# A change to a kernel

A Trainium2 kernel in raw Bass. Each change is traced through the code before it is run; then its result is given, and at the end why.

## The inputs

The reference program's inputs, by name, type and shape:

~~~text
x: float32 [32, 96, 48, 48]
L0_conv_in_proj_w: float32 [96, 96]
L0_conv_in_proj_b: float32 [96]
L0_conv_skip_w: float32 [1, 1, 5]
L0_conv_skip_b: float32 [1]
L0_conv_conv2d_w: float32 [96, 1, 3, 3]
L0_conv_conv2d_b: float32 [96]
L0_conv_local_w: float32 [96, 1, 3, 3]
L0_conv_local_b: float32 [96]
L0_conv_bn_gamma: float32 [96]
L0_conv_bn_beta: float32 [96]
L0_conv_x_proj_w: float32 [2, 38, 96]
L0_conv_dt_projs_w: float32 [2, 96, 6]
L0_conv_dt_projs_b: float32 [2, 96]
L0_conv_A_logs: float32 [192, 16]
L0_conv_Ds: float32 [192]
L0_conv_norm_gamma: float32 [96]
L0_conv_norm_beta: float32 [96]
L0_conv_out_proj_w: float32 [96, 96]
L0_conv_out_proj_b: float32 [96]
L0_ffn_W1: float32 [384, 96]
L0_ffn_b1: float32 [384]
L0_ffn_W2: float32 [96, 384]
L0_ffn_b2: float32 [96]
L1_conv_weight: float32 [96, 96, 3, 3]
L1_conv_bias: float32 [96]
L1_conv_offset_w: float32 [18, 96, 3, 3]
L1_conv_offset_b: float32 [18]
L1_conv_mask_w: float32 [9, 96, 3, 3]
L1_conv_mask_b: float32 [9]
L1_ffn_W1: float32 [384, 96]
L1_ffn_b1: float32 [384]
L1_ffn_W2: float32 [96, 384]
L1_ffn_b2: float32 [96]
~~~

## The kernel

This version passes the check below. Parts that the changes do not touch are left out, as marked.

~~~python
import numpy as np
import concourse.bass as bass
from concourse import mybir
from contextlib import ExitStack
F32 = mybir.dt.float32
BF16 = mybir.dt.bfloat16
F16 = mybir.dt.float16
FP8 = mybir.dt.float8e5
I32 = mybir.dt.int32
ALU = mybir.AluOpType
ACT = mybir.ActivationFunctionType
AX = mybir.AxisListType
IMAGES, C, H, W = 32, 96, 48, 48
L = H * W
PH, PW = H + 2, W + 2
CH = 8 * W
NCH = L // CH
P = 128
NT = L // P
K, N, DTR = 2, 16, 6
SC = 2 * CH
NSC = L // SC
HID = 4 * C
NHID = HID // P
TAPS = 9
CENTRE = (H // 2) * W + W // 2
MAGIC = 1.5 * 2.0 ** 23
# ... lines 28 to 35 stand in the diff
    c["centring"] = (np.eye(C) - 1.0 / C).astype(np.float32)
    c["mean"] = np.full((C, C), 1.0 / C, np.float32)
    c["ones"] = np.ones((P, P), np.float32)
    j, i = np.meshgrid(np.arange(P), np.arange(P), indexing="ij")
    c["before"] = (j < i).astype(np.float32)
# ... lines 41 to 60 left out
def build_program(nc, I, out, B=IMAGES):
    with ExitStack() as top:
        def sbt(ctx, name, shape, dt=F32):
            return ctx.enter_context(nc.sbuf_tensor(name, shape, dt))
        def sems(ctx, *names):
            got = {n: ctx.enter_context(nc.semaphore(n)) for n in names}
            return got
        ps = top.enter_context(nc.psum_tensor("ps", [P, 8, 512], F32))
        sorted_dram = nc.dram_tensor("sorted_rows", [L, C], F32, kind="Internal").ap()
        yrows_dram = nc.dram_tensor("scan_rows", [L, C], F32, kind="Internal").ap()
# ... lines 71 to 77 stand in the diff
        mean = sb("mean", [C, C])
        eps6 = sb("eps6", [P, 1])
# ... lines 80 to 95 left out
        first = lambda name, shape, dt=F32: sbt(early, name, shape, dt)
# ... lines 97 to 103 left out
        before = first("before", [P, P])
# ... lines 105 to 112 left out
        def clear(own, dma_sems):
            nc.all_engine_barrier()
            with nc.Block() as block:
                @block.sync
                def _(sp):
                    for s in own[0::4]:
                        sp.sem_clear(s)
                @block.tensor
                def _(pe):
                    for s in own[1::4]:
                        pe.sem_clear(s)
                @block.scalar
                def _(act):
                    for s in own[2::4]:
                        act.sem_clear(s)
                @block.vector
                def _(dve):
                    for s in own[3::4]:
                        dve.sem_clear(s)
                @block.gpsimd
                def _(pool):
                    for s in dma_sems:
                        pool.dma_reset(range(s.num, s.num + 1))
                        pool.sem_clear(s)
            nc.all_engine_barrier()
        with ExitStack() as ctx:
# ... lines 139 to 158 left out
            with nc.Block() as block:
                @block.sync
                def _(sp):
# ... lines 162 to 167 left out
                def _(pe):
# ... lines 169 to 177 left out
                def _(act):
# ... lines 179 to 196 left out
                def _(dve):
# ... lines 198 to 207 left out
                    for k in range(5):
                        dve.wait_ge(S["w_band"], k + 1)
                        dve.scalar_tensor_tensor(out=band[:], in0=shifts[:, k, :], scalar=skip_w[:, k:k + 1],
                                                 in1=band[:], op0=ALU.mult, op1=ALU.add).then_inc(S["w_band"], 1)
                    dve.tensor_tensor(col["ds"], col["ds0"], col["ds1"], ALU.add)
                    dve.tensor_scalar(col["n_g"], col["n_g"], -0.5 / C, None, ALU.mult)
# ... lines 214 to 220 left out
            nc.all_engine_barrier()
        with ExitStack() as loop:
# ... lines 223 to 229 stand in the diff
                     *[f"s_dtr{g}" for g in range(CG)], *[f"s_dxr{g}" for g in range(CG)],
                     *[f"s_crep{i}" for i in range(CRING)],
# ... lines 232 to 235 left out
            own = [s for s in S.values() if s not in dma]
            weights = dict(ident=ident, centring=centring, mean=mean, ones=ones, before=before, w_conv=w_conv,
                           w_local=w_local, w_bc=w_bc, w_dt=w_dt, pick=pick, sel=sel, col=col, a_neg=a_neg, eps5=eps5,
                           eps6=eps6, zsum=zsum, stats=stats)
            dram = dict(x=I["x"], sorted=sorted_dram, yrows=yrows_dram, local=local_dram,
                        mamba=mamba_dram, c=c_dram)
            with ExitStack() as ctx:
                F = sems(top, "f_border")
                with nc.Block() as block:
                    @block.sync
                    def _(sp):
# ... lines 247 to 249 left out
                    def _(dve):
# ... lines 251 to 268 left out
        with ExitStack() as ctx:
# ... lines 270 to 276 left out
            with nc.Block() as block:
                @block.vector
                def _(dve):
# ... lines 280 to 298 left out
                def _(act):
# ... lines 300 to 306 left out
                def _(pe):
                    pe.wait_ge(S["m_mean"], 1)
                    pe.matmul(ps[0:C, 0, 0:B], band[:], zsum[:], start=True, stop=True).then_inc(S["m_z"], 1)
            nc.all_engine_barrier()
        early.close()
        with ExitStack() as loop:
# ... lines 313 to 325 left out
            got = [S[f"p_got{i}"] for i in range(GRING)]
            own = [s for s in S.values() if s not in got]
            with ExitStack() as ctx:
                Z = sems(top, "z_set", "z_done")
                zero_rows = sbt(ctx, "zero_rows", [PH, CORNERS * C])
                with nc.Block() as block:
                    @block.vector
                    def _(dve):
                        dve.memset(w_off[:], 0.0).then_inc(Z["z_set"], 1)
                        dve.memset(off_bias[:], 0.0).then_inc(Z["z_set"], 1)
                        dve.memset(zero_rows[:], 0.0).then_inc(Z["z_set"], 1)
# ... lines 337 to 339 left out
                    def _(sp):
                        sp.wait_ge(Z["z_set"], 3)
                        for table in tables:
                            for r in range(PH):
                                sp.dma_start(table[r * PW:(r + 1) * PW], zero_rows[:]).then_inc(Z["z_done"], 16)
                        sp.dma_start(M["base"][:, 0].rearrange("p a b -> p (a b)"), I["base_y"]).then_inc(Z["z_done"], 16)
                        sp.dma_start(M["base"][:, 1].rearrange("p a b -> p (a b)"), I["base_x"]).then_inc(Z["z_done"], 16)
                        sp.dma_start(flat(w_def), I["w_def"]).then_inc(Z["z_done"], 16)
                        sp.dma_start(w_off[:, :, 0:3 * TAPS],
                                     I["w_off"].rearrange("c (k o) -> c k o", o=3 * TAPS)).then_inc(Z["z_done"], 16)
# ... lines 350 to 371 stand in the diff
ROUND = NG * CG
STEPS = Q * ROUND
# ... lines 374 to 378 left out
E_GATHER = 5
GATHERS = 2
# ... lines 381 to 383 left out
O_REP = O_DIST + 9
O_CMP = 26
O_RANK = O_CMP + NT + 1
SCATTERS = 2
# ... lines 388 to 398 left out
def pass_one_memory(sbt, ctx):
    b = lambda name, shape, dt=F32: sbt(ctx, name, shape, dt)
# ... lines 401 to 407 stand in the diff
        rank_o=b("rank_o", [P, NT], I32), rank_s=b("rank_s", [P, NT], I32), rank_e=b("rank_e", [P, NT], I32),
        xs=b("xs", [C, L]), y=b("y", [C, L]),
        mag=b("mag", [C, SC]), one_e=b("one_e", [C, SC]), rel=b("rel", [C, SC]), rest=b("rest", [C, SC]),
        bq=b("bq", [C, 2, SC], BF16), cq=b("cq", [2 * N, SC]),
        dtr=b("dtr", [P, 2, CG, SC]), dxr=b("dxr", [P, 2, CG, SC]), crep=b("crep", [P, CRING, SC]),
        decay=b("decay", [P, 3, SC]), h=b("h", [P, HR, SC]), hc=b("hc", [P, HC, SC]), carry=b("carry", [P, 2, ROUND]))
def pass_one(nc, ps, S, M, Wt, dram, e_image, s_image, o_image, n_image):
    E, Sc, O, Nx = e_image is not None, s_image is not None, o_image is not None, n_image is not None
    TPC = CH // P
    TPS = SC // P
    BY, BS, BV = 0, 6, 7
    col, ident = Wt["col"], Wt["ident"]
    x, xn, xpad, sim, rows, unit = (M[n] for n in ("x", "xn", "xpad", "sim", "rows", "unit"))
    inv, newton, squares = (M["work"][:, i, :] for i in range(3))
    eout = (M["eout"][:], M["work"][:, 0:2, :].rearrange("p a b -> p (a b)"))
# ... lines 423 to 431 left out
    def wide(first, parts, n=SC):
# ... lines 433 to 446 left out
        return sum(kept(w) for w in range(s + 1))
    rounds = [q for q in range(1, Q) if Sc] + [Q] * O
    def before(q):
# ... lines 450 to 459 left out
        for kind, at in (("back", back_at), ("eback", eback_at), ("seq", seq_at), ("dt", dt_at), ("bc", bc_at)):
# ... lines 461 to 465 left out
    def wait_free(pe, key):
        if use[key] < 2:
            return
        kind, i = order_of_use[use[key] - 2]
        pe.wait_ge(S[{"dt": "s_relu", "bc": "s_r1", "step": "s_scanned", "back": "s_yrows", "eback": "e_out",
                      "seq": "s_xs"}[kind]], before(i) + 1 if kind in ("dt", "bc") else i + 1)
    def sub_chunk(u, start, length, count=NCH):
        v = u - start
        return (v // length, v % length) if 0 <= v < length * count else (None, None)
    with nc.Block() as block:
        @block.sync
        def _(sp):
# ... lines 478 to 482 left out
            def spread_steps(q):
# ... lines 484 to 487 left out
                sp.wait_ge(S["s_dtx"], before(q) + 1)
                spread(q, mag, dxr, "s_dxr")
            def spread_c(g):
                q = g // NG
                if q >= 1:
                    sp.wait_ge(S["s_cstored"], 16 * (before(q) + 1))
                if g >= CRING:
                    sp.wait_ge(S["s_weighted"], CG * (g - CRING + 1))
                for j in range(NG):
                    n = NG * (g % NG) + j
                    sp.dma_start(crep[j * GS:(j + 1) * GS, g % CRING, :],
                                 dram["c"][q % 2, n:n + 1, :].partition_broadcast(GS)).then_inc(S[f"s_crep{g % CRING}"], 16)
            def store_c(q):
                sp.wait_ge(S["s_cq"], before(q) + 1)
                if Sc and q >= 2:
                    sp.wait_ge(S["s_weighted"], ROUND * (q - 1))
                sp.dma_start(dram["c"][q % 2], cq[N:2 * N, :]).then_inc(S["s_cstored"], 16)
# ... lines 505 to 515 left out
            for s in range(STEPS):
# ... lines 517 to 524 left out
                if Nx and s == LOAD_X:
                    if O:
                        sp.wait_ge(S["o_turned"], NCH)
                        sp.wait_ge(S["o_centre"], 1)
                    sp.dma_start(x[:], dram["x"][n_image]).then_inc(S["n_x"], 16)
# ... lines 530 to 535 stand in the diff
            if E:
                sp.wait_ge(S["e_saved0"], 32)
                sp.wait_ge(S["e_saved1"], 16)
            if O:
                sp.wait_ge(S["o_stored"], 16 * NCH)
# ... lines 541 to 545 left out
        def _(pe):
# ... lines 547 to 603 left out
            def normalise(s):
# ... lines 605 to 616 left out
                if c is not None and part == 1:
                    pe.wait_ge(S["n_sq"], c + 1)
                    pe.matmul(ps[0:C, BS, 0:CH], Wt["mean"][:], squares, start=True, stop=True).then_inc(S["n_var"], 1)
                c, part = sub_chunk(s, CONV, 3)
                if c is not None:
                    if part == 0:
                        pe.wait_ge(S["n_xn"], min(c + 2, NCH))
                        if c >= 1:
                            pe.wait_ge(S["n_silu"], c)
                        elif O:
                            pe.wait_ge(S["o_local"], NCH)
# ... lines 628 to 633 left out
            def order(s):
# ... lines 635 to 641 left out
                if s == O_DIST:
                    pe.wait_ge(S["o_rows"], NCH)
                    pe.matmul(ps[:, BS, 0:C], x[:, CENTRE:CENTRE + 1].to_broadcast([C, P]), ident[0:C, 0:C], start=True,
                              stop=True).then_inc(S["o_centre"], 1)
                c, _ = sub_chunk(s, O_REP, 1)
                if c is not None:
                    if c == 0:
                        pe.wait_ge(S["o_dist"], 1)
                    else:
                        pe.wait_ge(S["o_sim"], c)
                    for t in range(TPC):
                        m = pe.transpose(ps[:, BS, t * P:(t + 1) * P],
                                         M["dist"][:, TPC * c + t:TPC * c + t + 1].to_broadcast([P, P]), ident[:])
                    m.then_inc(S["o_rep"], 1)
                t, _ = sub_chunk(s, O_CMP + 1, 1, NT)
                if t is not None:
# ... lines 658 to 663 stand in the diff
                        m = pe.matmul(ps[:, BS, b:b + 1], M["cmp"][:, t % 2, b * P:(b + 1) * P], M["one"][:],
                                      start=False, stop=False, skip_group_check=True)
                    m.then_inc(S["o_ranked"], 1)
            def local_conv(s):
                c, part = sub_chunk(s, LOCAL, LPARTS)
                if c is not None and part < LPARTS - 1:
                    if part == 0 and c >= 1:
                        pe.wait_ge(S["o_local"], c)
                    for t in range(LTAPS * part, min(LTAPS * part + LTAPS, TAPS)):
                        m = pe.matmul(ps[0:C, BV, 0:CH], Wt["w_local"][:, t, :],
                                      xpad[:, 8 * c + t // 3:8 * c + t // 3 + 8, t % 3:t % 3 + W],
                                      start=(t == 0), stop=(t == TAPS - 1))
                    if part == LPARTS - 2:
                        m.then_inc(S["o_lconv"], 1)
# ... lines 678 to 701 left out
        def _(act):
# ... lines 703 to 795 left out
            def order(s):
# ... lines 797 to 815 left out
                c, _ = sub_chunk(s, O_REP, 1)
# ... lines 817 to 889 left out
        def _(dve):
# ... lines 891 to 909 left out
            def recurrence(v):
# ... lines 911 to 918 left out
                first = 0.0
                if q % NSC:
                    dve.wait_ge(S["s_carried"], kept_until(v - ROUND))
                    first = carry[:, (q - 1) % 2, v % ROUND:v % ROUND + 1]
# ... lines 923 to 925 left out
            def take_sum(q):
# ... lines 927 to 933 left out
                else:
                    dve.wait_ge(S["s_y"], q)
                    dve.tensor_tensor(y[:, part], y[:, part], wide(BY, C), ALU.add).then_inc(S["s_y"], 1)
# ... lines 937 to 941 left out
            def normalise(s):
                c, part = sub_chunk(s, NORM, 3)
                if c is not None and part == 2:
# ... lines 945 to 951 left out
                    dve.scalar_tensor_tensor(out=centred, in0=centred, scalar=-0.5,
                                             in1=var.rearrange("p (r x) -> p r x", x=W), op0=ALU.mult,
                                             op1=ALU.mult, accum_out=M["zpart"][:, c:c + 1]).then_inc(S["n_xn"], 1)
                if s == NORM + 3 * NCH + 1:
                    dve.wait_ge(S["n_xn"], NCH)
                    dve.tensor_reduce(Wt["zsum"][:, bass.ds(n_image, 1)], M["zpart"][:], AX.X, ALU.add)
            def order(s):
                rlen, flag, dist = M["rlen"], M["flag"], M["dist"]
                length, apart = ps[:, BS, CH:CH + NT + 1], ps[:, BS, CH + P // 2:CH + P // 2 + NT]
                across = lambda ap: ap.unsqueeze(2).to_broadcast([P, ap.shape[1], C])
                if s == O_DIST + 2:
                    dve.wait_ge(S["o_rowsq"], 1)
                    dve.tensor_reduce(rlen[:], unit[:], AX.X, ALU.add).then_inc(S["o_len"], 1)
                if s == O_DIST + 4:
# ... lines 966 to 969 left out
                    step(dve.tensor_tensor(unit[:], rows[:], across(length), ALU.mult))
# ... lines 971 to 974 left out
                if s == O_DIST + 7:
                    dve.wait_ge(S["o_diffsq"], 1)
                    step(dve.tensor_reduce(apart, unit[:, 0:NT, :], AX.X, ALU.add))
                if s == O_DIST + 8:
                    step(dve.tensor_tensor(apart, apart, flag[:, 0:NT], ALU.add))
                    step(dve.tensor_scalar(flag[:, CEN_TILE:], flag[:, CEN_TILE:], -1.0, 1.0, ALU.mult, ALU.add))
# ... lines 981 to 989 stand in the diff
                        if E:
# ... lines 991 to 1000 stand in the diff
                    dve.tensor_copy(M["rank_s"][:], M["rank_o"][:]).then_inc(S["o_rank"], 1)
            def local_conv(s):
                c, part = sub_chunk(s, LOCAL + LPARTS, LPARTS)
                if c is not None and part == 1:
                    dve.wait_ge(S["o_local"], c + 1)
                    dve.bn_stats(Wt["stats"][:, bass.ds(o_image * NCH + c, 1), :].rearrange("p a b -> p (a b)"),
                                 M["local"][:, c % 2, :]).then_inc(S["o_stats"], 1)
            def end(s):
                n = s - E_NORM
                var_y, inv_y, sq_y, root_y = (M[name] for name in ("var_y", "inv_y", "sq_y", "root_y"))
                if n == 1:
                    dve.wait_ge(S["e_sq"], 1)
                    dve.tensor_reduce(var_y[:], unit[:, 0:NT, :], AX.X, ALU.add).then_inc(S["e_var"], 1)
                if n == 3:
# ... lines 1015 to 1017 left out
                    dve.scalar_tensor_tensor(out=root_y[:], in0=root_y[:], scalar=-3.0 * C, in1=inv_y[:],
                                             op0=ALU.add, op1=ALU.mult).then_inc(S["e_inv"], 1)
# ... lines 1020 to 1045 left out
        def _(pool):
            def softplus(q):
                pool.wait_ge(S["s_log"], before(q) + 1)
                pool.wait_ge(S["s_err"], before(q) + 1)
                pool.tensor_tensor(mag[:], one_e[:], mag[:], ALU.subtract).then_inc(S["s_soft"], 1)
            def step_sizes(q):
                pool.wait_ge(S["s_relu"], before(q) + 1)
                pool.wait_ge(S["s_soft"], before(q) + 1)
                pool.tensor_tensor(rel[:], rel[:], mag[:], ALU.add).then_inc(S["s_sum"], 1)
            def step_inputs(q):
                pool.wait_ge(S["s_sum"], before(q) + 1)
                pool.tensor_tensor(mag[:], rel[:], xs[:, span(q)], ALU.mult).then_inc(S["s_dtx"], 1)
            def remainder_low(q):
                pool.wait_ge(S["s_mid"], before(q) + 1)
                pool.tensor_tensor(rest[:], rest[:], bq[:, q % 2, :], ALU.subtract).then_inc(S["s_r2"], 1)
            def order(s):
                g, _ = sub_chunk(s, O_RANK + 1, 1, NT // SCATTERS)
                if g is not None:
                    if g == 0:
                        pool.wait_ge(S["o_rank"], 1)
                        pool.wait_ge(S["o_rows"], NCH)
# ... lines 1067 to 1072 stand in the diff
                    pool.wait_ge(S["n_silu"], c + 1)
                    if O and c == 0:
                        pool.wait_ge(S["o_lconv"], NCH)
                    pool.tensor_copy(xpad[:, 1 + 8 * c:9 + 8 * c, 1:1 + W],
                                     x[:, chunk(c)].rearrange("p (r x) -> p r x", x=W))
            def gather(s):
                g, _ = sub_chunk(s, E_GATHER, 1, NT // GATHERS)
                if g is not None:
                    if g == 0:
                        pool.wait_ge(S["s_ystored"], 16)
                    for t in range(GATHERS * g, GATHERS * (g + 1)):
                        pool.indirect_dma_start(ended[:, t, :], None, dram["yrows"],
# ... lines 1085 to 1090 stand in the diff
                        pool.wait_ge(S[f"s_crep{g % CRING}"], 16 * NG * (g // CRING + 1))
                    pool.wait_ge(S["s_scanned"], s + 1)
                    if s >= HC:
                        pool.wait_ge(S["s_added"], s - HC + 1)
                    pool.tensor_tensor(hc[:, s % HC, :], h[:, s % HR, :], crep[:, g % CRING, :],
                                       ALU.mult).then_inc(S["s_weighted"], 1)
# ... lines 1097 to 1115 left out
TILES = CH // P
# ... lines 1117 to 1122 left out
def pass_two_memory(sbt, ctx):
    b = lambda name, shape, dt=F32: sbt(ctx, name, shape, dt)
    return dict(
        x2=[b("x2_0", [C, L]), b("x2_1", [C, L])], x_t=b("x_t", [C, L]), local=b("local_t", [C, L]),
        mix=b("mix", [C, L]), wg=b("wg", [C, C]), xn=b("xn2", [C, PH, PW]), xflat=b("xflat", [C, CH]),
# ... lines 1128 to 1132 left out
        base=b("base", [P, 2, NT, TAPS]), pos=b("pos", [P, 2, NT, TAPS]), fl=b("fl", [P, 2, NT, TAPS]),
        up=b("up", [P, 2, NT, TAPS]), wlow=b("wlow", [P, 2, NT, TAPS]), sig=b("sig", [P, NT, TAPS]),
# ... lines 1135 to 1143 stand in the diff
    h16, r16, hq, y16, z16 = M["h16"], M["r16"], M["hq"], M["y16"], M["z16"]
    LASTP = NCH - 1
    PERIODS = NCH * stages
    places = [(u // PERIOD, u % PERIOD) for u in range(PERIODS * PERIOD)]
    def of_c(w):
        k, p = divmod(w, NCH)
        r, c = (k + 1, p + 1) if p < LASTP else (k + 2, 0)
        return (r, c) if has(r) else None
    def of_d(w):
# ... lines 1153 to 1176 stand in the diff
    def indexed(r, second):
        events = [(k, part) for k in range(stages) for part in ((k, True), (k + 1, False)) if has(part[0])]
# ... lines 1179 to 1185 stand in the diff
    for w in range(PERIODS):
        turns += [("c", w)] * (of_c(w) is not None) + [("e", w)] * (of_e(w) is not None)
    turn = {x: i for i, x in enumerate(turns)}
    KIND = {"c": 0, "e": 1}
    def turn_before(kind, w):
        past = [turn[kind, v] + 1 for v in range(w) if (kind, v) in turn]
        return past[-1] if past else 0
    done = [0]
    def positions(dve, first, last, idx, wts, splits):
# ... lines 1195 to 1213 left out
        dve.tensor_scalar(idx[:, r], up[:, 0], float(PW + 1), None, ALU.add).then_inc(S["p_idx"], 1)
# ... lines 1215 to 1218 left out
        for a in range(2):
            dve.tensor_tensor(wts[:, r, :, 2 * a], up[:, a], wlow[:, 1], ALU.mult)
            dve.tensor_tensor(wts[:, r, :, 2 * a + 1], up[:, a], pos[:, 1], ALU.mult)
    with nc.Block() as block:
        @block.sync
        def _(sp):
            outs = stored = 0
            for w in range(PERIODS):
                c, d, f, n = of_c(w), of_d(w), of_f(w), next_one(w)
                if w % NCH == LASTP - 1 and n is not None:
                    if c is not None:
                        sp.wait_ge(S["p_mix"], nth(of_c, w) + 1)
                    sp.dma_start(M["local"][:], dram["local"][image(n)]).then_inc(S["p_local"], 16)
# ... lines 1232 to 1246 stand in the diff
                                y0 = 8 * d[1] + r + 1 - a
                                dst = view[y0:y0 + 2 * ROWT - 1:2, 1 - b:1 - b + W, 2 * a + b, :]
                                sp.dma_start(dst.rearrange("t x c -> x t c"),
# ... lines 1250 to 1255 stand in the diff
                    sp.dma_start(M["x_t"][:], dram["x"][image(n)]).then_inc(S["p_x"], 16)
            if outs:
                sp.wait_ge(S["p_out"], 16 * outs)
# ... lines 1259 to 1261 left out
        def _(pool):
            for g in issued:
                r, t = of_tile(g)
                if g - GRING >= -1 and of_tile(g - GRING) is not None:
                    pool.wait_ge(S["p_tturn"], 3 * (turned_before(g - GRING + 1) + 1))
                if t == 0:
                    pool.wait_ge(S["p_idx"], indexed(r, False))
                    pool.wait_ge(S["p_store"], 8 * 16 * nth(of_d, NCH * r))
# ... lines 1270 to 1276 stand in the diff
                tiles = [g for g in issued if slot(g) == i]
                if tiles:
                    pool.wait_ge(S[f"p_got{i}"], 16 * TAPS * len(tiles))
        @block.tensor
        def _(pe):
            def turn_samples(t, part):
                n = 3 * turned_before(t) + part
                if t >= 1:
                    pe.wait_ge(S["p_prod"], 2 * nth(of_tile, t - 1) + min(part, 1) + 1)
# ... lines 1286 to 1291 left out
            def convolve(w):
                pe.wait_ge(S["p_cols"], 3 * (turned_before(TILES * w) + 1))
                if nth(of_e, w):
                    pe.wait_ge(S["p_xq3"], nth(of_e, w))
                if of_d(w) is not None:
                    pe.wait_ge(S["p_row"], nth(of_d, w) + 1)
# ... lines 1298 to 1303 left out
            def norm(n, ready, count, src, bank):
                pe.wait_ge(S[ready], count)
                pe.matmul(ps[0:C, bank, 0:CH], Wt["centring"][:], src, start=True, stop=True).then_inc(S["p_ctr" + n], 1)
            def variance(n, c, sq, *before):
                pe.wait_ge(S["p_sq" + n], c + 1)
                for name, count in before:
                    if count > 0:
                        pe.wait_ge(S[name], count)
                pe.matmul(ps[0:C, BV, 0:CH], Wt["mean"][:], sq[:], start=True, stop=True).then_inc(S["p_var" + n], 1)
# ... lines 1313 to 1329 left out
            for w, u in places:
# ... lines 1331 to 1409 left out
                if u == 10 and c is not None:
                    if q is not None:
                        pe.wait_ge(S["p_offs"], nq + 1)
                    norm("2", "p_x2", nc_ + 1, x2[side(c[0])][:, part(c[1])], BM)
# ... lines 1414 to 1416 left out
        def _(act):
            act.preload_act_table_set("natural_log_exp_and_others")
            def columns(t, third):
# ... lines 1420 to 1426 stand in the diff
                act.activation(M["cols"][:, e % 2, 4 * third:4 * third + k, (v % TILES) * P:(v % TILES + 1) * P],
                               ps[0:C, BT + n % 2, 0:k * P].rearrange("p (a b) -> p a b", b=P),
# ... lines 1429 to 1444 left out
            def quantized(kind, w):
                act.wait_ge(S["p_bias"], turn[kind, w] + 1)
# ... lines 1447 to 1510 left out
        def _(dve):
# ... lines 1512 to 1536 left out
            def add_corner(g, half, q):
# ... lines 1538 to 1541 left out
                k0, k1, rows, _ = corners(g, half)
# ... lines 1543 to 1552 left out
                dve.scalar_tensor_tensor(out=M["x3"][:, part(c)], in0=ps[0:C, BN, 0:CH], scalar=col["def_b"],
                                         in1=x2[side(r)][:, part(c)], op0=ALU.add, op1=ALU.add).then_inc(S["p_x3"], 1)
# ... lines 1555 to 1658 left out
def kernel(**inputs):
# ... lines 1660 to 1663 left out
    I = {k: nc.dram_tensor(f"in_{k}", v.shape, mybir.dt.from_np(v.dtype), kind="ExternalInput").ap()
# ... lines 1665 to 1669 left out
~~~

## The check

Each version is built for the chip and then run in the instruction-level simulator with its race detector on. The run must end, and the outputs must be finite and agree with the reference within bounds. A version can fail by a data race, a semaphore race, a deadlock, NaN or inf, wrong values, a read of memory that it has not written, or a refusal by the build. The simulator fills memory that was never written with NaN and refuses most reads of bytes that still belong to an earlier tile. The race detector takes semaphore waits and drains, with what follows from them, as order. Queue order serves between TensorE's matmuls and transposes, except in the row-tile case below; on another engine it does not order a compute instruction's write after an earlier compute instruction's read, whatever the distance. It also counts as data races, when nothing orders them, two engines on one PSUM bank and 32-partition quadrant, reads included; two matmuls from different row tiles of one tiling mode into one bank and quadrant; and two Pool instructions in which different Q7 cores both read or both write the same 16 partitions, the cores being counted from each operand's start partition. A wait on an engine's compute instruction covers its earlier compute instructions. Most reads of SBUF or PSUM bytes last written under another tensor's name are refused, padding included.

## Change 1, to the kernel above

~~~diff
--- before.py
+++ after.py
@@ -28,8 +28,8 @@
 LOG_MAX = 78.28
 GRING = 4
 AHEAD = 2
-TOGETHER = 4
 CORNERS = 4
+TABLES = 3
 def shape_constants():
     c = {}
     c["ident"] = np.eye(P, dtype=np.float32)
@@ -71,7 +71,7 @@
         local_dram = nc.dram_tensor("local_all", [B, C, L], F32, kind="Internal").ap()
         c_dram = nc.dram_tensor("c_rows", [2, N, SC], F32, kind="Internal").ap()
         mamba_dram = nc.dram_tensor("mamba_all", [B, C, L], F32, kind="Internal").ap()
-        tables = [nc.dram_tensor(f"corners_{i}", [PH * PW, CORNERS * C], F32, kind="Internal").ap() for i in range(2)]
+        tables = [nc.dram_tensor(f"corners_{i}", [PH * PW, CORNERS * C], F32, kind="Internal").ap() for i in range(TABLES)]
         sb = lambda name, shape, dt=F32: sbt(top, name, shape, dt)
         ident = sb("ident", [P, P])
         centring = sb("centring", [C, C])
@@ -223,7 +223,7 @@
             M = pass_one_memory(sbt, loop)
             S = sems(loop, "n_x", "n_ctr", "n_sq", "n_var", "n_inv", "n_xn", "n_conv", "n_silu", "a_step", "v_step",
                      "o_turned", "o_rows", "o_centre", "o_rowsq", "o_len", "o_root", "o_diff",
-                     "o_diffsq", "o_dist", "o_rep", "o_sim", "o_cmp", "o_ranked", "o_lconv", "o_local", "o_stats",
+                     "o_diffsq", "o_dist", "o_rep", "o_sim", "o_cmp", "o_tie", "o_same", "o_ranked", "o_lconv", "o_local", "o_stats",
                      "o_stored", "o_rank", "o_scatter",
                      "s_rows", "s_turned", "s_xs", "s_bc", "s_dt", "s_hi", "s_cq", "s_cstored", "s_r1", "s_mid", "s_r2", "s_lo",
                      "s_abs", "s_exp", "s_one", "s_err", "s_soft", "s_log", "s_relu", "s_sum", "s_dtx",
@@ -350,22 +350,15 @@
                         sp.dma_start(off_bias[0:3 * TAPS], I["cols"][0:3 * TAPS, 50:51],
                                      allow_slow_non_contiguous=True).then_inc(Z["z_done"], 16)
                         sp.dma_start(sel_off[:], I["sel_off"]).then_inc(Z["z_done"], 16)
-                        sp.wait_ge(Z["z_done"], 16 * (2 * PH + 6))
+                        sp.wait_ge(Z["z_done"], 16 * (TABLES * PH + 6))
                 nc.all_engine_barrier()
             weights = dict(ident=ident, centring=centring, mean=mean, eps5=eps5, eps6=eps6, w_out=w_out, gate=gate,
                            bn_scale=bn_scale, bn_shift=bn_shift, col=col, w1q=w1q, w2q=w2q, b1q=b1q, b2q=b2q,
                            w_off=w_off, off_bias=off_bias, sel_off=sel_off, w_def=w_def)
             dram = dict(x=I["x"], local=local_dram, mamba=mamba_dram, tables=tables, out=out)
-            def stages(first, count, image=None):
-                number = (lambda r: first + r) if image is None else (lambda r: image + r)
-                pass_two(nc, ps, S, M, weights, dram, first % 2, count, lambda r: 0 <= first + r < B, number)
-                clear(own, got)
-            full = max(0, B - 3) // TOGETHER
-            stages(-2, 3)
-            if full:
-                with nc.Fori(0, full, hint_back_edge=True) as group:
-                    stages(1, TOGETHER, TOGETHER * group + 1)
-            stages(TOGETHER * full + 1, B - TOGETHER * full)
+            pass_two(nc, ps, S, M, weights, dram, B + 3, lambda r: 0 <= r - 2 < B,
+                     lambda r: r - 2)
+            clear(own, got)
 Q = K * NSC
 NG, CG = 4, 3
 GS = C // CG
@@ -401,7 +394,7 @@
     return dict(
         x=b("x_in", [C, L]), xn=b("xnp", [P, PH, PW]), xpad=b("xcp", [C, PH, PW]), sim=b("sim", [P, L]),
         rows=b("rows", [P, NT + 1, C]), unit=b("unit", [P, NT + 1, C]), cmp=b("cmp", [P, 2, L], BF16),
-        tie=b("tie", [P, 2, P], BF16), one=b("one", [P, 1], BF16), work=b("work", [C, 3, CH]), local=b("local_c", [C, 2, CH]), eout=b("eout", [C, SC]),
+        tie=b("tie", [P, 2, P], BF16), same=b("same", [P, P]), one=b("one", [P, 1], BF16), work=b("work", [C, 3, CH]), local=b("local_c", [C, 2, CH]), eout=b("eout", [C, SC]),
         zpart=b("zpart", [C, NCH]), rlen=b("rlen", [P, NT + 1]), flag=b("flag", [P, NT + 1]), dist=b("dist", [P, NT]),
         not_after=b("not_after", [P, NT]), var_y=b("var_y", [P, NT]),
         inv_y=b("inv_y", [P, NT]), sq_y=b("sq_y", [P, NT]), root_y=b("root_y", [P, NT]),
@@ -530,6 +523,7 @@
                 if O and s == LOAD_ROWS:
                     sp.wait_ge(S["o_scatter"], 16 * NT)
                     sp.wait_ge(S["o_cmp"], NT)
+                    sp.wait_ge(S["o_tie"], NT)
                     sp.dma_start(ordered, dram["sorted"].rearrange("(t p) c -> p t c", p=P)).then_inc(S["s_rows"], 16)
             if backs:
                 sp.wait_ge(S["s_ystored"], 16 * len(backs))
@@ -658,6 +652,7 @@
                     if t == 0:
                         pe.wait_ge(S["o_sim"], NCH)
                     pe.wait_ge(S["o_cmp"], t + 1)
+                    pe.wait_ge(S["o_tie"], t + 1)
                     m = pe.matmul(ps[:, BS, t:t + 1], M["tie"][:, t % 2, :], M["one"][:], start=(t == 0),
                                   stop=(t == NT - 1), skip_group_check=True)
                     for b in range(t + 1, NT):
@@ -981,9 +976,6 @@
                     dve.tensor_scalar(dist[:], apart, flag[:, CEN_TILE:], None, ALU.mult).then_inc(S["o_dist"], 1)
                 t, _ = sub_chunk(s, O_CMP, 1, NT)
                 if t is not None:
-                    cmp, tie = M["cmp"][:, t % 2, :], M["tie"][:, t % 2, :]
-                    value = dist[:, t:t + 1]
-                    e = (t + 1) * P
                     if t == 0:
                         dve.wait_ge(S["o_dist"], 1)
                         dve.wait_ge(S["o_sim"], NCH)
@@ -991,10 +983,9 @@
                             dve.wait_ge(S["e_back"], NSC)
                     if t >= 2:
                         dve.wait_ge(S["o_ranked"], t - 1)
-                    dve.tensor_scalar(cmp[:, t * P:L], sim[:, t * P:L], value, float(t * P - L), ALU.is_ge, ALU.add,
-                                      accum_out=M["not_after"][:, t:t + 1])
-                    dve.scalar_tensor_tensor(out=tie, in0=sim[:, e - P:e], scalar=value, in1=Wt["before"][:],
-                                             op0=ALU.is_equal, op1=ALU.mult).then_inc(S["o_cmp"], 1)
+                    dve.tensor_scalar(M["cmp"][:, t % 2, t * P:L], sim[:, t * P:L], dist[:, t:t + 1],
+                                      float(t * P - L), ALU.is_ge, ALU.add,
+                                      accum_out=M["not_after"][:, t:t + 1]).then_inc(S["o_cmp"], 1)
                 if s == O_RANK:
                     dve.wait_ge(S["o_ranked"], NT)
                     step(dve.tensor_tensor(M["rank_o"][:], ps[:, BS, 0:NT], M["not_after"][:], ALU.subtract))
@@ -1067,6 +1058,21 @@
                     for t in range(SCATTERS * g, SCATTERS * (g + 1)):
                         pool.indirect_dma_start(dram["sorted"], bass.IndirectOffsetOnAxis(M["rank_o"][:, t:t + 1], 0),
                                                 rows[:, t, :], None).then_inc(S["o_scatter"], 16)
+            def ties(s):
+                t, _ = sub_chunk(s, O_CMP, 1, NT)
+                if t is not None:
+                    if t == 0:
+                        pool.wait_ge(S["o_dist"], 1)
+                        pool.wait_ge(S["o_sim"], NCH)
+                    if t >= 2:
+                        pool.wait_ge(S["o_ranked"], t - 1)
+                    if t >= 1:
+                        pool.wait_ge(S["o_tie"], t)
+                    pool.tensor_scalar(M["same"][:], sim[:, t * P:(t + 1) * P], M["dist"][:, t:t + 1], None,
+                                       ALU.is_equal).then_inc(S["o_same"], 1)
+                    pool.wait_ge(S["o_same"], t + 1)
+                    pool.tensor_tensor(M["tie"][:, t % 2, :], M["same"][:], Wt["before"][:],
+                                       ALU.mult).then_inc(S["o_tie"], 1)
             def pad(s):
                 c, part = sub_chunk(s, CONV + 3, 3)
                 if c is not None and part == 0:
@@ -1085,6 +1091,8 @@
                                                 bass.IndirectOffsetOnAxis(M["rank_e"][:, t:t + 1], 0)
                                                 ).then_inc(S["e_gather"], 16)
             for s in range(STEPS):
+                if O:
+                    ties(s)
                 if Sc:
                     g = s // CG
                     if s % CG == 0:
@@ -1135,9 +1143,10 @@
         idx=[b(f"idx{i}", [P, NT, TAPS], I32) for i in range(2)],
         wts=[b(f"wts{i}", [P, NT, TAPS, CORNERS]) for i in range(2)],
         G=b("G", [P, GRING, TAPS, CORNERS * C]), cols=b("cols_t", [C, 2, TAPS, CH]), x3=b("x3", [C, L]))
-def pass_two(nc, ps, S, M, Wt, dram, parity, stages, has, image):
+def pass_two(nc, ps, S, M, Wt, dram, stages, has, image):
     x2 = M["x2"]
-    side = lambda r: (parity + r) % 2
+    side = lambda r: r % 2
+    table = lambda r: dram["tables"][r % TABLES]
     BM, BN, BV, BH, BT, BW = 0, 1, 2, 3, 5, 7
     col, ident = Wt["col"], Wt["ident"]
     part = lambda c: slice(c * CH, (c + 1) * CH)
@@ -1153,24 +1162,29 @@
         k, p = divmod(w, NCH)
         return (k + 1, p) if has(k + 1) else None
     def of_e(w):
-        r, c = divmod(w - 1, NCH)
+        r, c = divmod(w - 2, NCH)
         return (r, c) if has(r) else None
     def of_f(w):
-        r, c = divmod(w - 2, NCH)
+        r, c = divmod(w - 3, NCH)
         return (r, c) if has(r) else None
     def of_q(w):
         r, c = divmod(w - 1, NCH)
         return (r + 1, c) if has(r + 1) else None
     def of_tile(g):
-        r, t = divmod(g, NT)
+        r, t = divmod(g - TILES, NT)
         return (r, t) if has(r) else None
     def next_one(w):
         return w // NCH + 2 if has(w // NCH + 2) else None
-    def nth(role, w, first=0):
-        return sum(role(v) is not None for v in range(first, w))
+    passed = {}
+    def nth(role, w):
+        if w <= 0:
+            return 0
+        if (role, w) not in passed:
+            passed[role, w] = nth(role, w - 1) + (role(w - 1) is not None)
+        return passed[role, w]
     def in_stages(role, w):
         return w >= 0 and role(w) is not None
-    turned_before = lambda slot: nth(of_tile, slot - 1, -1)
+    turned_before = lambda slot: nth(of_tile, slot - 1)
     split_before = lambda w: nth(of_q, w)
     def next_before(w):
         return sum(has(k + 2) for k in range(w // NCH))
@@ -1179,7 +1193,7 @@
         return [part for _, part in events].index((r, second)) + 1
     issued = [g for g in range(AHEAD, NT * stages + AHEAD) if of_tile(g) is not None]
     def slot(g):
-        return (g + NT * parity) % GRING
+        return g % GRING
     def landed(g):
         return sum(slot(w) == slot(g) for w in issued if w <= g)
     turns = []
@@ -1232,15 +1246,9 @@
                     if c is not None:
                         sp.wait_ge(S["p_proj"], nth(of_c, w) + 1)
                     sp.dma_start(M["mix"][:], dram["mamba"][image(n)]).then_inc(S["p_mamba"], 16)
-                if f is not None:
-                    sp.wait_ge(S["p_y"], nth(of_f, w) + 1)
-                    if outs:
-                        sp.wait_ge(S["p_out"], 16 * outs)
-                    sp.dma_start(dram["out"][image(f[0])][:, part(f[1])], M["x3"][:, part(f[1])]).then_inc(S["p_out"], 16)
-                    outs += 1
                 if d is not None:
                     sp.wait_ge(S["p_row"], nth(of_d, w) + 1)
-                    view = dram["tables"][side(d[0])].rearrange("(y x) (q c) -> y x q c", x=PW, c=C)
+                    view = table(d[0]).rearrange("(y x) (q c) -> y x q c", x=PW, c=C)
                     for a in range(2):
                         for b in range(2):
                             for r in range(2):
@@ -1250,6 +1258,12 @@
                                              M["prow"][r * W:(r + 1) * W, d[1] % 2]).then_inc(S["p_store"], 16)
                                 stored += 16
                     sp.wait_ge(S["p_store"], stored)
+                if f is not None:
+                    sp.wait_ge(S["p_y"], nth(of_f, w) + 1)
+                    if outs:
+                        sp.wait_ge(S["p_out"], 16 * outs)
+                    sp.dma_start(dram["out"][image(f[0])][:, part(f[1])], M["x3"][:, part(f[1])]).then_inc(S["p_out"], 16)
+                    outs += 1
                 if w % NCH == LASTP - 1 and n is not None:
                     if c is not None:
                         sp.wait_ge(S["p_x2"], nth(of_c, w) + 1)
@@ -1270,7 +1284,7 @@
                 if t == WTILES:
                     pool.wait_ge(S["p_idx"], indexed(r, True))
                 for k in range(TAPS):
-                    pool.indirect_dma_start(M["G"][:, slot(g), k, :], None, dram["tables"][side(r)],
+                    pool.indirect_dma_start(M["G"][:, slot(g), k, :], None, table(r),
                                             bass.IndirectOffsetOnAxis(M["idx"][side(r)][:, t, k:k + 1], 0)
                                             ).then_inc(S[f"p_got{slot(g)}"], 16)
             for i in range(GRING):
@@ -1420,7 +1434,7 @@
                 r, v = of_tile(t - 1)
                 n, e = 3 * turned_before(t) + third, v // TILES
                 act.wait_ge(S["p_tturn"], n + 1)
-                w = NCH * r + e - 1
+                w = NCH * r + e
                 if v % TILES == 0 and third == 0 and in_stages(of_e, w):
                     act.wait_ge(S["p_conv"], nth(of_e, w) + 1)
                 k = min(4, TAPS - 4 * third)
~~~

### Trace

**Step 1. Hunks in order.**
- Constants: `TOGETHER` goes, `TABLES = 3` comes.
- `tables`: three DRAM tensors `[2500, 384]` instead of two.
- Pass-one semaphores: `o_tie` and `o_same` are added.
- The zeroing wait becomes `16 * (TABLES * PH + 6)`. The three-part `stages` driver and its `Fori` become one `pass_two` of `B + 3` stages with one `clear`.
- `same` `[P, P]` fp32 joins pass-one memory.
- SP (`LOAD_ROWS`) and PE (tie matmul) gain `o_tie` waits.
- VectorE loses the tie instruction. Its `o_cmp` increment moves to the compare.
- Pool gains `ties(s)`, called first in each step.
- `pass_two`: `parity` goes, `table(r)` takes `r % TABLES`, and `of_e`, `of_f` and `of_tile` shift one period. `nth` is memoised and `slot` is `g % GRING`.
- SP's output store moves after the table stores. Gathers read `table(r)`. `columns` uses `w = NCH * r + e`.

**Step 2. Operands of `ties`.** `M["same"]`, `sim`, `dist` and `Wt["before"]` are SBUF fp32, and `tie` is SBUF bf16. No PSUM is touched, which Pool could not reach. Every operand starts at partition 0, so core k handles partitions 16k..16k+15 in each instruction. The scalar is a `[P, 1]` fp32 slice. `same` is written by the first instruction and read by the second, under its own name. `before` is already in the weights dict and was read there by the removed VectorE line. The Trainium skill's GPSIMD page warns that consecutive Pool instructions are no barrier. Here `pool.wait_ge(S["o_same"], t + 1)` separates the two.

**Step 3. Do Pool's trips race on `same` or `tie`?**
- t=0: waits `o_dist`≥1 and `o_sim`≥6, writes `same`, `o_same`=1, writes tie slot 0, `o_tie`=1.
- t=1: waits `o_tie`≥1, so the read of `same` is over; slot 1.
- t=9: waits `o_ranked`≥8 (matmuls of t=0..7 done, slot 1 last read at t=7) and `o_tie`≥9.
- t=17: waits `o_ranked`≥16, which covers t=15, and `o_tie`≥17; ends with `o_tie`=18.

Each overwrite follows the earlier read by a wait. Only Pool increments either semaphore, so no wait has two possible sources.

**Step 4. Consumers.** PE at step `O_CMP + 1 + t` waits `o_cmp`≥t+1 and now `o_tie`≥t+1 before reading `tie[t % 2]` and `cmp[t % 2]`. Both are needed, since two engines now write them, and both are present. VectorE's compare still waits `o_ranked`≥t-1 before overwriting `cmp`. `not_after` is read at `O_RANK` after `o_ranked`≥18, hence after all compares. The values match the old fused form: equality as 0 or 1, times `before`, rounded exactly to bf16.

**Step 5. Is anything that Pool reads overwritten early?** SP's load into `ordered` waited `o_cmp`≥18, which covered both old reads of `sim`. It now also waits `o_tie`≥18, which covers Pool's. `ordered`'s definition is left out, but this pair fits a view over `sim`. The compare's `e_back` wait guards something whose alias is not printed; `tie` and `same` are tensors of their own. `dist` is written at `O_DIST + 8` only, and the next image follows a `clear` with barriers.

**Step 6. Does Pool block a cycle?** At step 26+t Pool needs `o_ranked`≥t-1, which PE raises at step 26+t-1 for tile t-2. That needs `o_tie`≥t-1, which Pool raised at step 26+t-2. Pool has already issued `hc` through step 25+t. At t=0 it needs `o_sim`≥6 at step 26, the same wait VectorE makes at step 26. Each of these dependencies points to an earlier step. PE's and ScalarE's remaining waits are left out.

**Step 7. Space and zeroing.** `same` adds 512 bytes per partition; the whole sum cannot be formed, because `CRING`, `HR`, `HC` and several weights are hidden. The three tables give 3·50 + 6 = 156 DMAs, and the wait is 16·156. The loop runs over `tables`, so the third table's border is zeroed.

**Step 8. Stage range.** Images are r=2..B+1. The last `of_e` is w = 6(B+1)+5+2 = 6(B+2)+1, the last `of_f` is 6(B+2)+2, and the last tile is g = 18(B+1)+17+3 = 18(B+2)+2. The limits are 6(B+3) and 18(B+3). Nothing falls off, so one call completes every image. At the front, the first tile is g=39 and negative arguments give `has` false.

**Step 9. Is the one-period shift consistent?** For chunk c, the last tile is g = 18r+3c+5 and `of_e` places it at w = 6r+c+2, so g = 3w-1. `convolve` waits `p_cols` at 3·(`nth(of_tile, 3w-1)`+1), which counts tile 3w-1 itself. In `columns`, w = 6r+e gives `of_e` index 6r+e-2, the earlier user of `cols[e % 2]`; for e=0 that is chunk 4 of the previous image, same parity. Both agree.

**Step 10. `nth` and `turned_before`.** The dropped `first=-1` counted tile -1 from an earlier call; now there is none. Recursion descends at most about 630 for B=32 even uncached, and the loops fill the cache in increasing order. Uses of `nth` in hidden lines are unseen.

**Step 11. Tables.** Stage k stores image k+1 while image k is gathered, and image k-1's last three tiles lie at slots 18k..18k+2. Two tables would collide at period 0, since k+1 and k-1 share parity. With three, image k+1 shares only with k-2, whose last tile is at 18(k-1)+2. SP's `p_row` wait comes most of a stage later; the chain of gather, product, PE turn and row that would carry it is partly left out. Gather reads wait `p_store`≥128·`nth(of_d, 6r)`, that is, all stores through image r.

**Step 12. Two-deep buffers.** `x2[side(r)]` chunk c is read at 6r+c+2 and rewritten for image r+2 at 6r+5+c, three periods later. `idx` and `wts` of image r are last used at slot 18(r+1)+2, in period 0 of stage r+1. Their first-part rewrite for r+2 is the `(k + 1, False)` event of stage r+1, whose exact period is hidden. Ring reuse waits 3·(`turned_before(g-3)`+1), which covers tile g-4.

**Step 13. SP order.** At w, SP now does `p_row`, eight stores, the `p_store` wait, then `p_y` and the output. Stores no longer wait for `p_y`, and outputs still wait for the prior `p_out`. No printed wait makes `p_y` of w precede `p_row` of w, or needs that output before the later `x_t` load. `p_store` at B=32 reaches 24576; no semaphore ceiling was checked against it.

**Step 14. Weighing.** No printed line yields a fault. The riskiest new access is Pool's read of `sim` for the ties against SP's later load, closed by `sp.wait_ge(S["o_tie"], NT)`. Next is the table reuse, given room by `r % TABLES`. What remains is hidden waits around `idx`, `wts` and `x2`, where a race would be the likeliest surprise. The forecast is a pass.

Verdict before the run: it passes the check (chance of passing: 75 in 100).

### Result

The version passed the check. It also gave the right result on a Trainium2 chip.

## Why change 1 passed

A near version produced NaN or inf:

~~~text
output 0 (32, 96, 48, 48): relative error nan (under 2e-2 is asked for); farthest at (31, 0, 32, 0): nan for 0.3193432092666626; 73728 of 7077888 elements are not finite
~~~

From that version to this one (the hunks that bear on the fault; 18 others are left out):

~~~diff
--- before.py
+++ after.py
@@ -356,9 +357,7 @@
                            w_off=w_off, off_bias=off_bias, sel_off=sel_off, w_def=w_def)
             dram = dict(x=I["x"], local=local_dram, mamba=mamba_dram, tables=tables, out=out)
-            def stages(first, count):
-                pass_two(nc, ps, S, M, weights, dram, first % 2, count, lambda r: 0 <= first + r < B,
-                         lambda r: first + r)
-                clear(own, got)
-            stages(-2, B + 2)
+            pass_two(nc, ps, S, M, weights, dram, B + 3, lambda r: 0 <= r - 2 < B,
+                     lambda r: r - 2)
+            clear(own, got)
 Q = K * NSC
 NG, CG = 4, 3
@@ -1148,8 +1163,8 @@
         return (k + 1, p) if has(k + 1) else None
     def of_e(w):
-        r, c = divmod(w - 1, NCH)
+        r, c = divmod(w - 2, NCH)
         return (r, c) if has(r) else None
     def of_f(w):
-        r, c = divmod(w - 2, NCH)
+        r, c = divmod(w - 3, NCH)
         return (r, c) if has(r) else None
     def of_q(w):
~~~

The riskiest point is the stage count of the single call: `B + 3` must leave room for roles that now trail further. Images are r = 2 to 33 at B = 32. With `divmod(w - 3, NCH)`, the last output store, r = 33 and c = 5, falls at w = 198 + 5 + 3 = 206. `PERIODS = NCH * stages` is 6 · 35 = 210, so it runs.

The near version called `stages(-2, B + 2)`: 34 stages, 204 periods, w up to 203. Its `of_f` used `w - 2`, which puts image 31's chunk 4 at w = 204 and chunk 5 at 205. Neither was issued. Two chunks are 2 · 96 · 384 = 73728 elements, exactly the message's count, and row 32 of the named element begins chunk 4. Those output bytes kept the NaN fill.

The passing kernel had a spare stage: its last call, `stages(29, 4)`, holds image 31 at r = 2, whose last store is w = 19 of 24.

`B + 2` with the shifted `w - 3` would lose w = 204 to 206, three chunks (not run). The rule is the loop bound in the code, with the check's NaN fill.

The trace in hindsight. Step 8 decided it: it recounted `of_f` to 6(B+2)+2 = 206 against 6(B+3) = 210, and concluded that nothing falls off, which is what the near version got wrong. Steps 3, 9 and 11 recount correctly: `o_ranked` waits, g = 3w-1, and the table shared only with k-2. The pass settles for this run the doubts of step 11 (table reuse across the left-out chain), step 12 (`idx` rewrite in a hidden period) and step 13 (`p_store` at 24576). Steps 5 and 6 leaned on left-out lines for the view behind `ordered` and for the other PE and ScalarE waits. No second fault was named.

To carry over. When calls of a software pipeline are merged into one, or a role is shifted later, compute the last period of each trailing role for the last item and compare it with the loop's bound.
